# A change to a kernel

A Trainium2 kernel in raw Bass. Each change is traced through the code before it is run; then its result is given, and at the end why.

## The inputs

From the reference program:

~~~python
kernel_name = 'mk_conv_preact_d2_conv_nchw256_r2_41809a'
~~~

The reference program's inputs, by name, type and shape:

~~~text
x: float32 [16, 128, 32, 32]
L0_conv_g1: float32 [128]
L0_conv_w_qkv: float32 [384, 128]
L0_conv_mem_kv: float32 [2, 4, 32, 4]
L0_conv_w_out: float32 [128, 128]
L0_conv_b_out: float32 [128]
L0_conv_g2: float32 [128]
L1_conv_expert_weight: float32 [3, 128, 128, 3, 3]
L1_conv_rconv_w: float32 [16, 128]
L1_conv_rconv_b: float32 [16]
L1_conv_fc_w: float32 [384, 256]
L1_conv_fc_b: float32 [384]
~~~

## The kernel

This version passes the check below. Parts that the changes do not touch are left out, as marked.

~~~python
from contextlib import ExitStack
import concourse.bass as bass
from concourse import mybir
F32 = mybir.dt.float32
F32R = mybir.dt.float32r
ALU = mybir.AluOpType
ACT = mybir.ActivationFunctionType
AX = mybir.AxisListType
def attention_condconv_kernel(
    nc: bass.Bass,
    x: bass.AP,
    g1: bass.AP,
    w_qkv: bass.AP,
    mem_kv: bass.AP,
    w_out: bass.AP,
    b_out: bass.AP,
    g2: bass.AP,
    expert_weight: bass.AP,
    rconv_w: bass.AP,
    rconv_b: bass.AP,
    fc_w: bass.AP,
    fc_b: bass.AP,
    out: bass.AP,
):
    B, C, H, W = x.shape
    N = H * W
    NT = N // 128
    _, HEADS, DH, MEM = mem_kv.shape
    HID = HEADS * DH
    K, CO, _, KH, KW = expert_weight.shape
    TAPS = KH * KW
    RC = rconv_w.shape[0]
    SP = 4
    CELL = (H // SP) * (W // SP)
    RF = RC * SP * SP
    GC = C // 32
    HH = H // 2
    QKV = 3 * HID
    QK = 2 * HID
    CEXT = C + 2
    GN_EPS, NORM_MIN = 1e-5, 1e-12
    assert C == 128 and HID == 128 and CO == 128 and HH * W == 512 and RF <= 512 and B % 2 == 0
    x_d = x.rearrange("b c h w -> b c (h w)")
    out_d = out.rearrange("b c h w -> b c (h w)")
    ctx = ExitStack()
    with ctx:
        def sb(name, shape, dt=F32):
            return ctx.enter_context(nc.sbuf_tensor(name, shape, dt))
        def psum(name, shape):
            return ctx.enter_context(nc.psum_tensor(name, shape, F32))
        def sem(name):
            return ctx.enter_context(nc.semaphore(name))
# ... lines 53 to 73 left out
        expert_raw = sb("expert_raw", [128, K, C * TAPS])
        experts = sb("experts", [128, K, TAPS * CO])
        rconv_raw = sb("rconv_raw", [RC, C])
        rconv_t = sb("rconv_t", [128, RC])
# ... lines 78 to 132 left out
        gate_n = sb("gate_n", [128, K])
        w_second = sb("w_second", [128, TAPS * CO])
        w_full = sb("w_full", [128, TAPS * CO])
        w_hi = [sb(f"w_hi{p}", [128, TAPS, CO], F32R) for p in range(2)]
        w_lo = [sb(f"w_lo{p}", [128, TAPS, CO], F32R) for p in range(2)]
        img_hi = [sb(f"img_hi{p}", [128, H, W], F32R) for p in range(2)]
        img_lo = [sb(f"img_lo{p}", [128, H, W], F32R) for p in range(2)]
# ... lines 140 to 144 left out
        result = [spare[:, N * p:N * p + N] for p in range(2)]
        w_first = spare[:, 2 * N:2 * N + TAPS * CO]
        ps_conv = [psum(f"ps_conv{h}", [128, 512]) for h in range(2)]
        ps_qkv = [psum(f"ps_qkv{h}", [128, 512]) for h in range(2)]
        ps_y = psum("ps_y", [128, 1024])
# ... lines 150 to 158 left out
        setup_act = sem("setup_act")
        expert_tiles = sem("expert_tiles")
        experts_ready = [sem(f"experts_ready{n}") for n in range(2)]
        xa_loaded = [sem(f"xa_loaded{p}") for p in range(2)]
        xb_loaded = [sem(f"xb_loaded{p}") for p in range(2)]
# ... lines 164 to 249 left out
        def tile(t):
            return slice(128 * t, 128 * t + 128)
        def half(h):
            return slice(512 * h, 512 * h + 512)
        def image(flat):
            return flat.rearrange("p (h w) -> p h w", w=W)
        def within(b):
            return not isinstance(b, int) or b < B
        def past(b, n):
            return not isinstance(b, int) or b >= n
        def slot_count(b, p):
            return 8 * (b - p) + 16
        OLDEST = 4
        STEPS = B + 5
        FIRST, LAST = 9, B - 1
        def run_steps(eng, step):
            for t in range(-1, FIRST):
                step(t, t % 2)
            with eng.Fori(FIRST, LAST - 1, 2) as i:
                step(i, FIRST % 2)
                step(i + 1, 1 - FIRST % 2)
            for t in range(LAST, STEPS):
                step(t, t % 2)
        GAP = 3
        def columns(j):
            if not isinstance(j, int):
                return slice(0, 2)
            return slice(0 if j < B else 1, 2 if j >= GAP else 1)
        def turn(part, t, p, age):
            j = t - age
            if not isinstance(j, int) or 0 <= j < B + GAP:
                part(j, (p - age) % 2)
        def do(part, t, p, age, *args):
            b = t - age
            if not isinstance(b, int) or 0 <= b < B:
                part(b, (p - age) % 2, *args)
        def once(part, t, at, *args):
            if isinstance(t, int) and t == at:
                part(*args)
        block = ctx.enter_context(nc.Block())
        @block.sync
        def _(sp):
            def load_xa(b, p):
                if past(b, 2):
                    sp.wait_ge(x1_done, b - 1)
                    sp.wait_ge(x1_hi_done, b - 1)
                sp.dma_start(xa[p][:, :], x_d[b]).then_inc(xa_loaded[p], 16)
            def load_xb(b, p):
                if past(b, 2):
                    sp.wait_ge(x2_done, b - 1)
                sp.dma_start(xb[p][:, :], x_d[b]).then_inc(xb_loaded[p], 16)
            def store(b, p):
                sp.wait_ge(result_done, 2 * (b + 1))
                sp.dma_start(out_d[b], result[p]).then_inc(stored[p], 16)
            def flat(img):
                return img[:, :, :].bitcast(F32).rearrange("p h w -> p (h w)")
            def shift_images(b, p):
                sp.wait_ge(img_hi_done, b + 1)
                sp.dma_start(flat(left_hi[p])[:, 1:N], flat(img_hi[p])[:, 0:N - 1]).then_inc(shifted[p], 16)
                sp.dma_start(flat(right_hi[p])[:, 0:N - 1], flat(img_hi[p])[:, 1:N]).then_inc(shifted[p], 16)
                sp.wait_ge(img_lo_done, b + 1)
                sp.dma_start(flat(left_lo[p])[:, 1:N], flat(img_lo[p])[:, 0:N - 1]).then_inc(shifted[p], 16)
                sp.dma_start(flat(right_lo[p])[:, 0:N - 1], flat(img_lo[p])[:, 1:N]).then_inc(shifted[p], 16)
            def load_constants():
                sp.dma_start(wqkv_raw[:, :, :], w_qkv.rearrange("(s o) c -> o s c", s=3)).then_inc(consts_loaded, 16)
                sp.dma_start(g1_c[:, :], g1.rearrange("(c a) -> c a", a=1)).then_inc(consts_loaded, 16)
                sp.dma_start(mem_c[:, :, :], mem_kv.rearrange("s h d m -> (h d) s m")).then_inc(consts_loaded, 16)
                sp.dma_start(wout_raw[:, :], w_out).then_inc(consts_loaded, 16)
                sp.dma_start(bias_raw[:, :], b_out.rearrange("(a c) -> a c", a=1).to_broadcast((128, C))).then_inc(consts_loaded, 16)
                sp.dma_start(rconv_raw[:, :], rconv_w).then_inc(consts_loaded, 16)
            def load_late_constants():
                sp.dma_start(g2_c[:, :], g2.rearrange("(c a) -> c a", a=1)).then_inc(late_consts_loaded, 16)
                sp.dma_start(rconv_bias[:, :], rconv_b.rearrange("(a r) -> a r", a=1).to_broadcast((128, RC))).then_inc(late_consts_loaded, 16)
                sp.dma_start(fc[:, :, 0:RF], fc_w.rearrange("(k c) j -> c k j", k=K)).then_inc(late_consts_loaded, 16)
                sp.dma_start(fc[:, :, RF:RF + 1], fc_b.rearrange("(k c a) -> c k a", k=K, a=1), allow_slow_non_contiguous=True).then_inc(late_consts_loaded, 16)
                sp.dma_start(expert_raw[:, :, :], expert_weight.rearrange("k o c i j -> o k (c i j)")).then_inc(experts_loaded, 16)
            def step(t, p):
                once(load_late_constants, t, 1)
                once(load_constants, t, 0)
                do(load_xa, t, p, -1)
                do(load_xb, t, p, 2)
                do(shift_images, t, p, 3)
                do(store, t, p, 4)
            run_steps(sp, step)
            for p in range(2):
                sp.wait_ge(stored[p], 16 * (B // 2))
        CONSTS, LATE_CONSTS = 16 * 6, 16 * 4
        EXPERT_GROUPS = [(k, first, min(4, TAPS - first)) for k in range(K) for first in range(0, TAPS, 4)]
        EXPERT_FILLS = len(EXPERT_GROUPS)
# ... lines 339 to 376 left out
            def gn1_shift(b, p):
                pool.wait_ge(rstd_done, b + 1)
                nc.gpsimd.tensor_tensor(shift1[p][:, :], nmean[p][:, 0:1], rstd[p][:, 0:1], ALU.mult).then_inc(shift1_done, 1)
            def normalise1(b, p):
                pool.wait_ge(xa_loaded[p], slot_count(b, p))
                if past(b, 1):
                    pool.wait_ge(x1_lo_done, b)
                    pool.wait_ge(x_t_ps, 2 * b)
                pool.wait_ge(shift1_done, b + 1).then_inc(x1_started, 1)
                nc.gpsimd.tensor_scalar(x1[:, :], xa[p][:, :], rstd[p][:, 0:1], shift1[p][:, :], ALU.mult, ALU.add).then_inc(x1_done, 1)
            def low1(b, p):
                pool.wait_ge(x1_done, b + 1)
                pool.wait_ge(x1_hi_done, b + 1)
                if past(b, 1):
                    pool.wait_ge(qkv_ps, NT * b)
                nc.gpsimd.tensor_tensor(x1_lo[:, :], x1[:, :], x1_hi[:, :].bitcast(F32), ALU.subtract).then_inc(x1_lo_done, 1)
            def rms1(b, p):
                pool.wait_ge(ssq1_done, b + 1)
                if past(b, 1):
                    pool.wait_ge(qkv_done, NT * b)
                    pool.wait_ge(x_scaled_done, b)
                nc.gpsimd.tensor_tensor(scale1[:, :], ssq1[:, :], minus_half[:, :], ALU.pow).then_inc(scale1_done, 1)
            def x_scale(b, p):
                pool.wait_ge(x_nt_done, 2 * (b + 1))
                pool.wait_ge(scale1_done, b + 1)
                nc.gpsimd.tensor_tensor(x_nt[p][:, :, 0:C], x_nt[p][:, :, 0:C],
                                        scale1[:, :].unsqueeze(2).to_broadcast((128, NT, C)),
                                        ALU.mult).then_inc(x_scaled_done, 1)
            def q_normalise(b, p):
                pool.wait_ge(q_rsum_done, b + 1)
                nc.gpsimd.tensor_tensor(q_exp[:, :, :], q_exp[:, :, :],
                                        q_rsum[:, :].unsqueeze(2).to_broadcast((128, NT * HEADS, DH)),
                                        ALU.mult).then_inc(q_norm_done, 1)
            def rms2(b, p):
                pool.wait_ge(ssq2_done, b + 1)
                if past(b, 1):
                    pool.wait_ge(y_scaled_done, 2 * b)
                nc.gpsimd.tensor_tensor(scale2[:, :], ssq2[:, :], minus_half[:, :], ALU.pow).then_inc(scale2_done, 1)
# ... lines 415 to 424 left out
            def filters_low(b, p):
                pool.wait_ge(w_full_done, b + 1)
                pool.wait_ge(w_hi_done, b + 1)
                if past(b, 2):
                    pool.wait_ge(conv_ps, 2 * (b - 1))
                nc.gpsimd.tensor_tensor(w_lo[p][:, :, :].rearrange("p t o -> p (t o)"), w_full[:, :],
                                        w_hi[p][:, :, :].bitcast(F32).rearrange("p t o -> p (t o)"),
                                        ALU.subtract).then_inc(w_lo_done, 1)
            def image_edges(b, p):
                pool.wait_ge(shifted[p], 32 * (b - p) + 64)
                for img, column in ((left_hi, 0), (left_lo, 0), (right_hi, W - 1), (right_lo, W - 1)):
                    last = nc.gpsimd.tensor_tensor(img[p][:, :, column:column + 1], zeros[:, :].unsqueeze(2), zeros[:, :].unsqueeze(2), ALU.add)
                last.then_inc(edges_done, 1)
# ... lines 438 to 451 left out
        def _(act):
            act.wait_ge(setup_dve, 1)
            nc.scalar.activation(wqk_hi[:, :], wqkv_t[:, 0:QK], ACT.Copy).then_inc(setup_act, 1)
            def squares1(b, p, h):
                act.wait_ge(x_t_ps, 2 * b + h + 1)
                if past(b, 1):
                    act.wait_ge(ssq1_done, b)
                    act.wait_ge(ssq1_sum_done, 2 * b)
                for t in range(NT // 2 * h, NT // 2 * (h + 1)):
                    last = nc.scalar.activation(squares[:, tile(t)], ps_qkv[h][:, tile(t % (NT // 2))], ACT.Square,
                                                accum_out=ssq1_sum[:, t:t + 1])
                last.then_inc(ssq1_sum_done, 1)
            def x_copy(b, p, h):
                if past(b, 2):
                    act.wait_ge(k_x_ps, b - 1)
                act.wait_ge(ssq1_sum_done, 2 * b + h + 1)
                nc.scalar.activation(x_nt[p][:, NT // 2 * h:NT // 2 * (h + 1), 0:C],
                                     ps_qkv[h][:, :].rearrange("p (t c) -> p t c", c=C), ACT.Copy).then_inc(x_nt_done, 1)
            def high1(b, p):
                act.wait_ge(shift1_done, b + 1)
                act.wait_ge(xa_loaded[p], slot_count(b, p))
                if past(b, 1):
                    act.wait_ge(qkv_ps, NT * b)
                    act.wait_ge(x1_lo_done, b)
                nc.scalar.activation(x1_hi[:, :], xa[p][:, :], ACT.Identity, bias=shift1[p][:, :], scale=rstd[p][:, 0:1]).then_inc(x1_hi_done, 1)
            def qkv_evacuate(b, p, t):
                if t == 0:
                    act.wait_ge(scale1_done, b + 1)
                    if past(b, 1):
                        act.wait_ge(k_sub_done, b)
                        act.wait_ge(q_sub_done, b)
                act.wait_ge(qkv_ps, NT * b + t + 1)
                nc.scalar.activation(qk[:, t, :], ps_qkv[t % 2][:, 0:QK], ACT.Copy, scale=scale1[:, t:t + 1]).then_inc(qkv_done, 1)
            def memk_exponent(b, p):
                act.wait_ge(memk_sub_done, b + 1)
                nc.scalar.activation(memk_exp[0:MEM, :], memk_exp[0:MEM, :], ACT.Exp).then_inc(memk_exp_done, 1)
            def k_exponent(b, p):
                act.wait_ge(k_sub_done, b + 1)
                nc.scalar.activation(k_exp[:, :, :], k_exp[:, :, :], ACT.Exp).then_inc(k_exp_done, 1)
            def q_exponent(b, p):
                act.wait_ge(q_sub_done, b + 1)
                nc.scalar.activation(q_exp[:, :, :], q_exp[:, :, :], ACT.Exp).then_inc(q_exp_done, 1)
            def k_x_evacuate(b, p):
                act.wait_ge(k_x_ps, b + 1)
                if past(b, 1):
                    act.wait_ge(x_k_ps, b)
                    act.wait_ge(k_rsum_done, b)
                nc.scalar.activation(k_x[:, :], ps_att[:, 0:CEXT], ACT.Copy).then_inc(k_x_done, 1)
            def x_k_evacuate(b, p):
                act.wait_ge(x_k_ps, b + 1)
                if past(b, 1):
                    act.wait_ge(context_ps, b)
                nc.scalar.activation(x_k[:, :], ps_att[:, 0:HID], ACT.Copy).then_inc(x_k_done, 1)
            def q_evacuate(b, p, h):
                if past(b, 2):
                    act.wait_ge(y_ps, b - 1)
                act.wait_ge(q_t_ps, 2 * b + h + 1)
                nc.scalar.activation(q_t[p][:, half(h)], ps_y[:, half(h)], ACT.Copy).then_inc(q_t_done, 1)
            def squares2(b, p):
                act.wait_ge(y_ps, b + 1)
                if past(b, 1):
                    act.wait_ge(ssq2_done, b)
                    act.wait_ge(ssq2_sum_done, b)
                    act.wait_ge(y_t_ps, 2 * b)
                for t in range(NT):
                    last = nc.scalar.activation(y_scaled[:, t, :], ps_y[:, tile(t)], ACT.Square, accum_out=ssq2_sum[:, t:t + 1])
                last.then_inc(ssq2_sum_done, 1)
            def y_scale(b, p, h):
                act.wait_ge(scale2_done, b + 1)
                act.wait_ge(ssq2_sum_done, b + 1)
                for t in range(NT // 2 * h, NT // 2 * (h + 1)):
                    last = nc.scalar.activation(y_scaled[:, t, :], ps_y[:, tile(t)], ACT.Copy, scale=scale2[:, t:t + 1])
                last.then_inc(y_scaled_done, 1)
            def image_high(b, p):
                act.wait_ge(nmean_done, b + GAP + 1)
                if past(b, 2):
                    act.wait_ge(conv_ps, 2 * (b - 1))
                nc.scalar.activation(img_hi[p][:, :, :], image(x2[p][:, :]), ACT.Identity, bias=nmean[(p + GAP) % 2][:, 1:2]).then_inc(img_hi_done, 1)
            def gate_exponent(b, p):
                act.wait_ge(route_zr_done, b + 1)
                nc.scalar.activation(route_e[:, :], route_zr[:, :], ACT.Exp, scale=-1.0).then_inc(route_e_done, 1)
            def filters_first(b, p):
                if not past(b, 1):
                    act.wait_ge(experts_ready[0], (EXPERT_FILLS + 1) // 2)
                    act.wait_ge(experts_ready[1], EXPERT_FILLS // 2)
                act.wait_ge(gate_n_done, b + 1)
                if past(b, 1):
                    act.wait_ge(w_second_done, b)
                nc.scalar.activation(w_first, experts[:, 0, :], ACT.Copy, scale=gate_n[:, 0:1]).then_inc(w_first_done, 1)
            def filters_high(b, p):
                act.wait_ge(w_full_done, b + 1)
                if past(b, 2):
                    act.wait_ge(conv_ps, 2 * (b - 1))
                nc.scalar.activation(w_hi[p][:, :, :].rearrange("p t o -> p (t o)"), w_full[:, :], ACT.Copy).then_inc(w_hi_done, 1)
            def results(b, p, h):
                if not past(b, 1):
                    act.wait_ge(expert_tiles, EXPERT_FILLS)
                act.wait_ge(gmean2_done, b + 1)
                act.wait_ge(conv_ps, 2 * b + h + 1)
                if past(b, 2):
                    act.wait_ge(stored[p], slot_count(b - 2, p))
                nc.scalar.activation(result[p][:, half(h)], ps_conv[h][:, :], ACT.Identity, bias=gmean2[p][:, :]).then_inc(result_done, 1)
            def expert_evacuate(n):
                k, first, taps = EXPERT_GROUPS[n]
                act.wait_ge(expert_tiles, n + 1)
                nc.scalar.activation(experts[:, k, first * CO:(first + taps) * CO], ps_conv[n % 2][:, 0:taps * CO], ACT.Copy).then_inc(experts_ready[n % 2], 1)
            def step(t, p):
                do(gate_exponent, t, p, 4)
                do(qkv_evacuate, t, p, 2, 4)
                do(qkv_evacuate, t, p, 2, 5)
                do(filters_first, t, p, 4)
                do(qkv_evacuate, t, p, 2, 6)
                do(qkv_evacuate, t, p, 2, 7)
                do(results, t, p, 5, 0)
                once(expert_evacuate, t, 3, 6)
                once(expert_evacuate, t, 2, 4)
                do(filters_high, t, p, 4)
                do(q_exponent, t, p, 2)
                do(y_scale, t, p, 3, 0)
                do(y_scale, t, p, 3, 1)
                do(high1, t, p, 1)
                do(squares1, t, p, 1, 0)
                do(memk_exponent, t, p, 2)
                do(k_exponent, t, p, 2)
                do(squares1, t, p, 1, 1)
                do(x_copy, t, p, 1, 0)
                do(results, t, p, 5, 1)
                do(k_x_evacuate, t, p, 2)
                do(x_copy, t, p, 1, 1)
                do(x_k_evacuate, t, p, 2)
                do(q_evacuate, t, p, 2, 0)
                once(expert_evacuate, t, 1, 0)
                do(qkv_evacuate, t, p, 1, 0)
                once(expert_evacuate, t, 3, 8)
                do(qkv_evacuate, t, p, 1, 1)
                do(q_evacuate, t, p, 2, 1)
                do(image_high, t, p, 3)
                do(qkv_evacuate, t, p, 1, 2)
                do(qkv_evacuate, t, p, 1, 3)
                do(squares2, t, p, 2)
                once(expert_evacuate, t, 1, 2)
            run_steps(act, step)
        @block.vector
        def _(dve):
            v = nc.vector
            def constants():
                dve.wait_ge(consts_loaded, CONSTS)
                dve.wait_ge(setup_pe, 1)
                v.tensor_scalar(wqkv_t[:, :], ps_y[:, 0:QKV], g1_c[:, :], None, ALU.mult)
                v.tensor_copy(rconv_t[:, :], ps_y[:, 512:512 + RC]).then_inc(setup_dve, 1)
                dve.wait_ge(setup_act, 1)
                v.tensor_tensor(wqk_lo[:, :], wqkv_t[:, 0:QK], wqk_hi[:, :].bitcast(F32), ALU.subtract).then_inc(setup_dve, 1)
                dve.wait_ge(setup_pe, 2)
                v.tensor_copy(wout_t[:, :], ps_att[:, 0:C])
                v.tensor_copy(memk_t[:, :], ps_att[0:MEM, 128:256])
                v.tensor_copy(memv_t[0:MEM, :], ps_att[0:MEM, 256:384])
                v.tensor_scalar(bias_share[:, :], bias_raw[:, :], 1.0 / HEADS, None, ALU.mult)
                v.tensor_reduce(memk_max[:, :], mem_c[:, 0, :], AX.X, ALU.max).then_inc(setup_dve, 1)
                dve.wait_ge(setup_dve, 3)
            def gn1_stats(b, p):
                dve.wait_ge(xa_loaded[p], slot_count(b, p))
                if past(b, 1):
                    dve.wait_ge(meanvar1_done, b)
                for h in range(2):
                    last = v.bn_stats(stats1[:, h, :], xa[p][:, half(h)])
                last.then_inc(stats1_done, 1)
            def gn1_aggregate(b, p):
                if past(b, 1):
                    dve.wait_ge(gmean_ps, b)
                    dve.wait_ge(spread_done, b)
                dve.wait_ge(stats1_done, b + 1).then_inc(stats1_read, 1)
                v.bn_aggr(meanvar[:, 0, :], stats1[:, :, :].rearrange("p h s -> p (h s)")).then_inc(meanvar1_done, 1)
            def means(j, p):
                dve.wait_ge(gmean_ps, j + 1)
                if past(j, 2) and within(j - 2):
                    dve.wait_ge(shift1_done, j - 1)
                if past(j, 2 + GAP):
                    dve.wait_ge(img_hi_done, j - 1 - GAP)
                    dve.wait_ge(img_lo_done, j - 1 - GAP)
                c = columns(j)
                v.tensor_scalar(nmean[p][:, c], ps_stat[:, c], -1.0, None, ALU.mult).then_inc(nmean_done, 1)
            def differences(j, p):
                dve.wait_ge(nmean_done, j + 1)
                c = columns(j)
                v.tensor_tensor(dev[:, c], meanvar[:, c, 0], nmean[p][:, c], ALU.add).then_inc(dev_done, 1)
            def spreads(j, p):
                dve.wait_ge(dev_done, j + 1)
                if past(j, 1):
                    dve.wait_ge(gvar_ps, j)
                c = columns(j)
                for i in range(c.start, c.stop):
                    last = v.scalar_tensor_tensor(spread[:, i:i + 1], dev[:, i:i + 1], dev[:, i:i + 1], meanvar[:, i, 1:2], ALU.mult, ALU.add)
                last.then_inc(spread_done, 1)
            def variances(j, p):
                dve.wait_ge(gvar_ps, j + 1)
                if past(j, 1):
                    dve.wait_ge(rstd_done, j)
                c = columns(j)
                v.tensor_scalar(gvar[:, c], ps_stat[:, c], GN_EPS, None, ALU.add).then_inc(gvar_done, 1)
            def rms1(b, p):
                dve.wait_ge(ssq1_sum_done, 2 * (b + 1))
                if past(b, 1):
                    dve.wait_ge(scale1_done, b)
                v.tensor_scalar(ssq1[:, :], ssq1_sum[:, :], 1.0 / C, NORM_MIN ** 2 / C, ALU.mult, ALU.max).then_inc(ssq1_done, 1)
            def k_halves(b, p):
                dve.wait_ge(qkv_done, NT * (b + 1))
                if past(b, 1):
                    dve.wait_ge(k_quarter_done, b)
                k = qk[:, :, HID:2 * HID]
                v.tensor_tensor(k_half[:, :, :], k[:, 0:NT // 2, :], k[:, NT // 2:NT, :], ALU.max).then_inc(k_half_done, 1)
            def k_quarters(b, p):
                dve.wait_ge(k_half_done, b + 1)
                if past(b, 1):
                    dve.wait_ge(k_part_done, b)
                v.tensor_tensor(k_quarter[:, :, :], k_half[:, 0:NT // 4, :], k_half[:, NT // 4:NT // 2, :], ALU.max).then_inc(k_quarter_done, 1)
            def k_partial_max(b, p):
                dve.wait_ge(k_quarter_done, b + 1)
                if past(b, 1):
                    dve.wait_ge(k_part_ps, b)
                v.tensor_tensor(k_max_part[:, :], k_quarter[:, 0, :], k_quarter[:, 1, :], ALU.max).then_inc(k_part_done, 1)
            def k_maximum(b, p):
                dve.wait_ge(k_part_ps, b + 1)
                if past(b, 1):
                    dve.wait_ge(k_max_all_done, b)
                v.tensor_reduce(k_max[:, :], ps_att[:, 0:128], AX.X, ALU.max).then_inc(k_max_done, 1)
            def k_maximum_all(b, p):
                dve.wait_ge(k_max_done, b + 1)
                if past(b, 1):
                    dve.wait_ge(k_shift_ps, b)
                v.tensor_scalar(k_max_all[:, :], k_max[:, :], memk_max[:, :], None, ALU.max).then_inc(k_max_all_done, 1)
            def k_subtract(b, p):
                dve.wait_ge(k_shift_ps, b + 1)
                if past(b, 1):
                    dve.wait_ge(context_ps, b)
                v.tensor_tensor(memk_exp[0:MEM, :], memk_t[:, :], ps_att[0:MEM, 0:HID], ALU.subtract).then_inc(memk_sub_done, 1)
                v.tensor_tensor(k_exp[:, :, :], qk[:, :, HID:2 * HID],
                                ps_att[:, 0:HID].unsqueeze(1).to_broadcast((128, NT, HID)), ALU.subtract).then_inc(k_sub_done, 1)
            def q_maximum(b, p):
                q = qk[:, :, 0:HID].rearrange("p t (h d) -> p t h d", h=HEADS)
                dve.wait_ge(qkv_done, NT * (b + 1))
                if past(b, 1):
                    dve.wait_ge(q_sub_done, b)
                v.tensor_reduce(q_max[:, :].rearrange("p (t h) -> p t h", h=HEADS), q, AX.X, ALU.max).then_inc(q_max_done, 1)
            def q_subtract(b, p):
                q = qk[:, :, 0:HID].rearrange("p t (h d) -> p t h d", h=HEADS)
                dve.wait_ge(q_max_done, b + 1)
                if past(b, 1):
                    dve.wait_ge(q_t_ps, 2 * b)
                v.tensor_tensor(q_exp[:, :, :].rearrange("p (t h) d -> p t h d", h=HEADS), q,
                                q_max[:, :].rearrange("p (t h) -> p t h", h=HEADS).unsqueeze(3).to_broadcast((128, NT, HEADS, DH)),
                                ALU.subtract).then_inc(q_sub_done, 1)
            def q_sums(b, p):
                dve.wait_ge(q_exp_done, b + 1)
                if past(b, 1):
                    dve.wait_ge(q_rsum_done, b)
                v.tensor_reduce(q_sum[:, :], q_exp[:, :, :], AX.X, ALU.add).then_inc(q_sum_done, 1)
            def q_reciprocal(b, p):
                dve.wait_ge(q_sum_done, b + 1)
                if past(b, 1):
                    dve.wait_ge(q_norm_done, b)
                v.reciprocal(q_rsum[:, :], q_sum[:, :]).then_inc(q_rsum_done, 1)
            def k_sums(b, p):
                dve.wait_ge(k_x_done, b + 1)
                if past(b, 1):
                    dve.wait_ge(mix_done, b)
                v.reciprocal(k_rsum[:, :], k_x[:, C:C + 1]).then_inc(k_rsum_done, 1)
            def context_mask(b, p):
                dve.wait_ge(context_ps, b + 1)
                if past(b, 1):
                    dve.wait_ge(mix_ps, b)
                v.tensor_tensor(context[:, :], ps_att[:, 0:HID], head_mask[:, :], ALU.mult).then_inc(context_done, 1)
            def mix_evacuate(b, p):
                dve.wait_ge(mix_ps, b + 1)
                dve.wait_ge(k_rsum_done, b + 1)
                if past(b, 2):
                    dve.wait_ge(y_ps, b - 1)
                v.scalar_tensor_tensor(mix[p][:, :], ps_att[:, 0:C], k_rsum[:, :], bias_share[:, :], ALU.mult, ALU.add).then_inc(mix_done, 1)
            def rms2_mean(b, p):
                dve.wait_ge(ssq2_sum_done, b + 1)
                if past(b, 1):
                    dve.wait_ge(scale2_done, b)
                v.tensor_scalar(ssq2[:, :], ssq2_sum[:, :], 1.0 / C, NORM_MIN ** 2 / C, ALU.mult, ALU.max).then_inc(ssq2_done, 1)
            def residual1(b, p):
                if not past(b, 1):
                    dve.wait_ge(late_consts_loaded, LATE_CONSTS)
                dve.wait_ge(y_t_ps, 2 * (b + 1))
                dve.wait_ge(xb_loaded[p], slot_count(b, p))
                if past(b, 2):
                    dve.wait_ge(img_hi_done, b - 1)
                    dve.wait_ge(img_lo_done, b - 1)
                    dve.wait_ge(pooled_done, b - 1)
                v.scalar_tensor_tensor(x2[p][:, :], ps_y[:, :], g2_c[:, :], xb[p][:, :], ALU.mult, ALU.add).then_inc(x2_done, 1)
            def gn2_stats(b, p):
                dve.wait_ge(x2_done, b + 1)
                if past(b, 1):
                    dve.wait_ge(meanvar2_done, b)
                for h in range(2):
                    last = v.bn_stats(stats2[:, h, :], x2[p][:, half(h)])
                last.then_inc(stats2_done, 1)
            def gn2_aggregate(b, p):
                if past(b, 1):
                    dve.wait_ge(gmean_ps, b + GAP)
                    dve.wait_ge(spread_done, b + GAP)
                dve.wait_ge(stats2_done, b + 1).then_inc(stats2_read, 1)
                v.bn_aggr(meanvar[:, 1, :], stats2[:, :, :].rearrange("p h s -> p (h s)")).then_inc(meanvar2_done, 1)
            def gn2_pool(b, p):
                dve.wait_ge(x2_done, b + 1)
                if past(b, 1):
                    dve.wait_ge(pooled_c_done, b)
                v.tensor_reduce(pooled[:, :].rearrange("p (i j) -> p i j", j=SP),
                                x2[p][:, :].rearrange("p (i a j b) -> p i j a b", i=SP, j=SP, b=W // SP), AX.XY, ALU.add).then_inc(pooled_done, 1)
            def gn2_centre(b, p):
                dve.wait_ge(nmean_done, b + GAP + 1)
                dve.wait_ge(pooled_done, b + 1)
                if past(b, 1):
                    dve.wait_ge(route_prod_done, b)
                v.tensor_scalar(pooled_c[:, :], pooled[:, :], 1.0 / CELL, nmean[(p + GAP) % 2][:, 1:2], ALU.mult, ALU.add).then_inc(pooled_c_done, 1)
            def image_low(b, p):
                dve.wait_ge(nmean_done, b + GAP + 1)
                dve.wait_ge(img_hi_done, b + 1)
                if past(b, 2):
                    dve.wait_ge(conv_ps, 2 * (b - 1))
                v.scalar_tensor_tensor(img_lo[p][:, :, :], image(x2[p][:, :]), nmean[(p + GAP) % 2][:, 1:2],
                                       img_hi[p][:, :, :].bitcast(F32), ALU.add, ALU.subtract).then_inc(img_lo_done, 1)
            def route_bias(b, p):
                dve.wait_ge(route_y_ps, b + 1)
                if past(b, 1):
                    dve.wait_ge(route_sum_done, b)
                v.tensor_tensor(route_y[:, 0:RF].rearrange("p (r s) -> p r s", s=SP * SP),
                                ps_stat[:, 0:RF].rearrange("p (r s) -> p r s", s=SP * SP),
                                rconv_bias[:, :].unsqueeze(2).to_broadcast((128, RC, SP * SP)), ALU.add).then_inc(route_y_done, 1)
            def route_sums(b, p):
                dve.wait_ge(route_y_done, b + 1)
                if past(b, 1):
                    dve.wait_ge(route_sum_done, b)
                    dve.wait_ge(route_zr_done, b)
                for k in range(K):
                    last = v.scalar_tensor_tensor(route_terms[:, k, :], route_y[:, :], 0.0, fc[:, k, :], ALU.max, ALU.mult,
                                                  accum_out=route_sum[:, k:k + 1])
                last.then_inc(route_sum_done, 1)
            def route_relu(b, p):
                dve.wait_ge(route_sum_done, b + 1)
                if past(b, 1):
                    dve.wait_ge(route_e_done, b)
                v.tensor_scalar(route_zr[:, :], route_sum[:, :], 0.0, None, ALU.max).then_inc(route_zr_done, 1)
            def gate_sum(b, p):
                dve.wait_ge(route_e_done, b + 1)
                if past(b, 1):
                    dve.wait_ge(gate_done, b)
                v.tensor_scalar(route_d[:, :], route_e[:, :], 1.0, None, ALU.add).then_inc(route_d_done, 1)
            def gate_reciprocal(b, p):
                dve.wait_ge(route_d_done, b + 1)
                if past(b, 1):
                    dve.wait_ge(gate_n_done, b)
                v.reciprocal(gate[:, :], route_d[:, :]).then_inc(gate_done, 1)
            def gate_scale(b, p):
                dve.wait_ge(gate_done, b + 1)
                dve.wait_ge(rstd_done, b + GAP + 1)
                if past(b, 1):
                    dve.wait_ge(w_full_done, b)
                    dve.wait_ge(w_first_done, b)
                v.tensor_scalar(gate_n[:, :], gate[:, :], rstd[(p + GAP) % 2][:, 1:2], None, ALU.mult).then_inc(gate_n_done, 1)
            def expert_evacuate(n):
                k, first, taps = EXPERT_GROUPS[n]
                dve.wait_ge(expert_tiles, n + 1)
                v.tensor_copy(experts[:, k, first * CO:(first + taps) * CO], ps_conv[n % 2][:, 0:taps * CO]).then_inc(experts_ready[n % 2], 1)
            def filters_second(b, p):
                if not past(b, 1):
                    dve.wait_ge(experts_ready[0], (EXPERT_FILLS + 1) // 2)
                    dve.wait_ge(experts_ready[1], EXPERT_FILLS // 2)
                dve.wait_ge(gate_n_done, b + 1)
                dve.wait_ge(w_first_done, b + 1)
                if past(b, 1):
                    dve.wait_ge(w_full_done, b)
                v.scalar_tensor_tensor(w_second[:, :], experts[:, 1, :], gate_n[:, 1:2], w_first, ALU.mult, ALU.add).then_inc(w_second_done, 1)
            def filters_third(b, p):
                dve.wait_ge(w_second_done, b + 1)
                if past(b, 1):
                    dve.wait_ge(w_hi_done, b)
                    dve.wait_ge(w_lo_done, b)
                v.scalar_tensor_tensor(w_full[:, :], experts[:, 2, :], gate_n[:, 2:3], w_second[:, :], ALU.mult, ALU.add).then_inc(w_taps_done, 1)
            def filters_centre(b, p):
                dve.wait_ge(w_taps_done, b + 1)
                centre = w_full[:, CO * (TAPS // 2):CO * (TAPS // 2 + 1)]
                v.tensor_tensor(centre, centre, ident[:, :], ALU.add).then_inc(w_full_done, 1)
            def gn2_mean(b, p):
                dve.wait_ge(nmean_done, b + GAP + 1)
                if past(b, 2):
                    dve.wait_ge(result_done, 2 * (b - 1))
                v.tensor_scalar(gmean2[p][:, :], nmean[(p + GAP) % 2][:, 1:2], -1.0, None, ALU.mult).then_inc(gmean2_done, 1)
            def step(t, p):
                do(q_subtract, t, p, 2)
                do(k_maximum, t, p, 2)
                do(k_maximum_all, t, p, 2)
                do(k_subtract, t, p, 2)
                do(q_sums, t, p, 2)
                do(q_reciprocal, t, p, 2)
                do(residual1, t, p, 3)
                do(gn2_stats, t, p, 3)
                do(rms1, t, p, 1)
                do(gn2_aggregate, t, p, 3)
                do(gn2_pool, t, p, 3)
                turn(means, t, p, 0)
                do(k_sums, t, p, 2)
                turn(differences, t, p, 0)
                do(gn2_centre, t, p, 3)
                turn(spreads, t, p, 0)
                do(context_mask, t, p, 2)
                turn(variances, t, p, 0)
                do(mix_evacuate, t, p, 2)
                once(expert_evacuate, t, 1, 1)
                do(gn2_mean, t, p, 4)
                once(constants, t, 0)
                do(gn1_stats, t, p, -1)
                once(expert_evacuate, t, 3, 7)
                do(route_bias, t, p, 3)
                once(expert_evacuate, t, 2, 5)
                do(route_sums, t, p, 3)
                do(route_relu, t, p, 3)
                do(rms2_mean, t, p, 2)
                do(gate_sum, t, p, 3)
                do(gate_reciprocal, t, p, 3)
                do(gate_scale, t, p, 3)
                do(image_low, t, p, 3)
                do(gn1_aggregate, t, p, -1)
                do(filters_second, t, p, 3)
                once(expert_evacuate, t, 1, 3)
                do(k_halves, t, p, 1)
                do(filters_third, t, p, 3)
                do(q_maximum, t, p, 1)
                do(k_quarters, t, p, 1)
                do(filters_centre, t, p, 3)
                do(k_partial_max, t, p, 1)
            run_steps(dve, step)
        @block.tensor
        def _(pe):
            mm = nc.tensor.matmul
            tr = nc.tensor.transpose
            def constants():
                pe.wait_ge(pool_consts, 1)
                pe.wait_ge(consts_loaded, CONSTS)
                for s in range(3):
                    tr(ps_y[:, tile(s)], wqkv_raw[:, s, :], ident[:, :])
                tr(ps_y[:, 512:512 + RC], rconv_raw[:, :], ident[0:RC, 0:RC]).then_inc(setup_pe, 1)
                tr(ps_att[:, 0:C], wout_raw[:, :], ident[:, :])
                tr(ps_att[0:MEM, 128:256], mem_c[:, 0, :], ident[:, :])
                tr(ps_att[0:MEM, 256:384], mem_c[:, 1, :], ident[:, :]).then_inc(setup_pe, 1)
                pe.wait_ge(setup_dve, 3)
            def expert_transpose(n):
                k, first, taps = EXPERT_GROUPS[n]
                if n == 0:
                    pe.wait_ge(experts_loaded, 16)
                if n >= 2:
                    pe.wait_ge(experts_ready[n % 2], n // 2)
                by_tap = expert_raw[:, k, :].rearrange("o (c t) -> o t c", t=TAPS)
                for tap in range(first, first + taps):
                    last = tr(ps_conv[n % 2][:, tile(tap - first)], by_tap[:, tap, :], ident[:, :])
                last.then_inc(expert_tiles, 1)
            def group_means(j, p):
                if not past(j, 1):
                    pe.wait_ge(pool_consts, 1)
                if within(j):
                    pe.wait_ge(meanvar1_done, j + 1)
                if past(j, GAP):
                    pe.wait_ge(meanvar2_done, j + 1 - GAP)
                if past(j, GAP + 1):
                    pe.wait_ge(route_y_done, j - GAP)
                elif past(j, 1):
                    pe.wait_ge(gvar_done, j)
                c = columns(j)
                mm(ps_stat[:, c], group_avg[:, :], meanvar[:, c, 0], start=True, stop=True).then_inc(gmean_ps, 1)
            def group_variances(j, p):
                pe.wait_ge(spread_done, j + 1)
                c = columns(j)
                mm(ps_stat[:, c], group_avg[:, :], spread[:, c], start=True, stop=True).then_inc(gvar_ps, 1)
            def x_transpose(b, p, h):
                pe.wait_ge(x1_done, b + 1)
                if past(b, 1):
                    pe.wait_ge(qkv_done, NT * b)
                for t in range(NT // 2):
                    last = tr(ps_qkv[h][:, tile(t)], x1[:, tile(NT // 2 * h + t)], ident[:, :])
                last.then_inc(x_t_ps, 1)
            def project(b, p, t):
                if t == 0:
                    pe.wait_ge(x1_lo_done, b + 1)
                    pe.wait_ge(x1_hi_done, b + 1)
                if t < 2:
                    pe.wait_ge(x_nt_done, 2 * b + t + 1)
                if t >= 2:
                    pe.wait_ge(qkv_done, NT * b + t - 1)
                o = ps_qkv[t % 2][:, 0:QK]
                mm(o, x1_hi[:, tile(t)], wqk_hi[:, :], start=True, stop=False)
                mm(o, x1_hi[:, tile(t)], wqk_lo[:, :], start=False, stop=False)
                mm(o, x1_lo[:, tile(t)], wqk_hi[:, :], start=False, stop=True).then_inc(qkv_ps, 1)
            def k_part_transpose(b, p):
                pe.wait_ge(k_part_done, b + 1)
                if past(b, 1):
                    pe.wait_ge(mix_done, b)
                tr(ps_att[:, 0:128], k_max_part[:, :], ident[:, :]).then_inc(k_part_ps, 1)
            def k_shift(b, p):
                pe.wait_ge(k_max_all_done, b + 1)
                mm(ps_att[:, 0:HID], k_max_all[:, :].to_broadcast((128, 128)), ident[:, :], start=True, stop=True).then_inc(k_shift_ps, 1)
            def key_contexts(b, p):
                pe.wait_ge(memk_exp_done, b + 1)
                pe.wait_ge(k_exp_done, b + 1)
                pe.wait_ge(x_scaled_done, b + 1)
                mm(ps_att[:, 0:CEXT], memk_exp[:, :], mem_ones[:, :], start=True, stop=False)
                for t in range(NT):
                    last = mm(ps_att[:, 0:CEXT], k_exp[:, t, :], x_nt[p][:, t, :], start=False, stop=(t == NT - 1))
                last.then_inc(k_x_ps, 1)
            def key_context_transpose(b, p):
                pe.wait_ge(k_x_done, b + 1)
                tr(ps_att[:, 0:HID], k_x[:, 0:C], ident[:, :]).then_inc(x_k_ps, 1)
            def contexts(b, p):
                pe.wait_ge(x_k_done, b + 1)
                mm(ps_att[:, 0:HID], memv_t[:, :], memk_exp[:, :], start=True, stop=False)
                mm(ps_att[:, 0:HID], wqkv_t[:, QK:QKV], x_k[:, :], start=False, stop=True).then_inc(context_ps, 1)
            def mixes(b, p):
                pe.wait_ge(context_done, b + 1)
                mm(ps_att[:, 0:C], context[:, :], wout_t[:, :], start=True, stop=True).then_inc(mix_ps, 1)
            def q_transpose(b, p, h):
                pe.wait_ge(q_norm_done, b + 1)
                if past(b, 1):
                    pe.wait_ge(x2_done, b)
                for t in range(NT // 2):
                    tt = NT // 2 * h + t
                    last = tr(ps_y[:, tile(tt)], q_exp[:, HEADS * tt:HEADS * (tt + 1), :].rearrange("p h d -> p (h d)"), ident[:, :])
                last.then_inc(q_t_ps, 1)
            def outputs(b, p):
                pe.wait_ge(mix_done, b + 1)
                pe.wait_ge(q_t_done, 2 * (b + 1))
                if past(b, 1):
                    pe.wait_ge(x2_done, b)
                for t in range(NT):
                    last = mm(ps_y[:, tile(t)], q_t[p][:, tile(t)], mix[p][:, :], start=True, stop=True)
                last.then_inc(y_ps, 1)
            def y_transpose(b, p, h):
                pe.wait_ge(y_scaled_done, 2 * b + h + 1)
                for t in range(NT // 2 * h, NT // 2 * (h + 1)):
                    last = tr(ps_y[:, tile(t)], y_scaled[:, t, :], ident[:, :])
                last.then_inc(y_t_ps, 1)
            def routing(b, p):
                pe.wait_ge(route_prod_done, b + 1)
                pe.wait_ge(rstd_done, b + GAP + 1)
                mm(ps_stat[:, 0:RF], rstd[(p + GAP) % 2][:, 1:2].to_broadcast((128, 128)), route_prod[:, :, :].rearrange("p r s -> p (r s)"),
                   start=True, stop=True).then_inc(route_y_ps, 1)
            TAP_ORDER = [TAPS // 2] + [tap for tap in range(TAPS) if tap != TAPS // 2]
            def convolution(b, p):
                pe.wait_ge(w_lo_done, b + 1)
                pe.wait_ge(img_lo_done, b + 1)
                pe.wait_ge(img_hi_done, b + 1)
                pe.wait_ge(edges_done, b + 1)
                for h in range(2):
                    if past(b, 1):
                        pe.wait_ge(result_done, 2 * (b - 1) + h + 1)
                    n = 0
                    for tap in TAP_ORDER:
                        down = tap // KW - 1
                        top, bottom = max(HH * h, -down), min(HH * (h + 1), H - down)
                        hi, lo = ((left_hi, left_lo), (img_hi, img_lo), (right_hi, right_lo))[tap % KW]
                        into = ps_conv[h][:, W * (top - HH * h):W * (bottom - HH * h)]
                        for weight, pixels in ((w_hi[p], hi[p]), (w_hi[p], lo[p]), (w_lo[p], hi[p])):
                            last = mm(into, weight[:, tap, :], pixels[:, top + down:bottom + down, :],
                                      start=(n == 0), stop=(n == 3 * TAPS - 1))
                            n += 1
                            if n == 3 * TAPS:
                                last.then_inc(conv_ps, 1)
                            yield
            def step(t, p):
                convolving = not isinstance(t, int) or OLDEST <= t < OLDEST + B
                products = convolution(t - OLDEST, (p - OLDEST) % 2) if convolving else iter(())
                def conv(n):
                    for _ in range(n):
                        next(products, None)
                conv(1)
                once(expert_transpose, t, 2, 6)
                conv(3)
                once(expert_transpose, t, 3, 8)
                conv(2)
                do(key_contexts, t, p, 2)
                do(project, t, p, 1, 0)
                conv(2)
                do(q_transpose, t, p, 2, 0)
                do(key_context_transpose, t, p, 2)
                turn(group_means, t, p, 0)
                do(q_transpose, t, p, 2, 1)
                do(contexts, t, p, 2)
                once(expert_transpose, t, 1, 1)
                do(project, t, p, 1, 1)
                conv(1)
                turn(group_variances, t, p, 0)
                do(mixes, t, p, 2)
                do(project, t, p, 1, 2)
                conv(1)
                do(project, t, p, 1, 3)
                do(outputs, t, p, 2)
                once(expert_transpose, t, 1, 2)
                do(routing, t, p, 3)
                conv(4)
                do(project, t, p, 1, 4)
                once(constants, t, 0)
                conv(1)
                do(project, t, p, 1, 5)
                conv(1)
                once(expert_transpose, t, 1, 3)
                conv(6)
                do(project, t, p, 1, 6)
                conv(1)
                do(project, t, p, 1, 7)
                conv(5)
                once(expert_transpose, t, 1, 4)
                once(expert_transpose, t, 1, 5)
                conv(1)
                once(expert_transpose, t, 2, 7)
                conv(14)
                once(expert_transpose, t, 0, 0)
                do(x_transpose, t, p, 0, 0)
                do(x_transpose, t, p, 0, 1)
                do(k_part_transpose, t, p, 1)
                conv(5)
                do(k_shift, t, p, 1)
                conv(5)
                do(y_transpose, t, p, 2, 0)
                do(y_transpose, t, p, 2, 1)
                conv(1)
            run_steps(pe, step)
_INS = ['x', 'L0_conv_g1', 'L0_conv_w_qkv', 'L0_conv_mem_kv', 'L0_conv_w_out', 'L0_conv_b_out', 'L0_conv_g2',
        'L1_conv_expert_weight', 'L1_conv_rconv_w', 'L1_conv_rconv_b', 'L1_conv_fc_w', 'L1_conv_fc_b']
def kernel(**inputs):
    import numpy as _np
    import concourse.bacc as _bacc
    from concourse import mybir as _mybir
    from concourse.bass_utils import run_bass_kernel_spmd as _run
    nc = _bacc.Bacc("TRN2", target_bir_lowering=False, num_devices=1)
    arrays, args = {}, []
    for name in _INS:
        a = _np.ascontiguousarray(inputs[name])
        arrays[f"in_{name}_dram"] = a
        args.append(nc.dram_tensor(f"in_{name}_dram", a.shape, _mybir.dt.from_np(a.dtype), kind="ExternalInput").ap())
    shape = inputs["x"].shape
    args.append(nc.dram_tensor("out_0_dram", shape, _mybir.dt.float32, kind="ExternalOutput").ap())
    attention_condconv_kernel(nc, *args)
    r = _run(nc, [arrays], core_ids=[0])
    return r.results[0]["out_0_dram"]
~~~

## The check

Each version is built for the chip and then run in the instruction-level simulator with its race detector on. The run must end, and the outputs must be finite and agree with the reference within bounds. A version can fail by a data race, a semaphore race, a deadlock, NaN or inf, wrong values, a read of memory that it has not written, or a refusal by the build. The simulator fills memory that was never written with NaN and refuses most reads of bytes that still belong to an earlier tile. The race detector takes semaphore waits and drains, with what follows from them, as order. Queue order serves between TensorE's matmuls and transposes, except in the row-tile case below; on another engine it does not order a compute instruction's write after an earlier compute instruction's read, whatever the distance. It also counts as data races, when nothing orders them, two engines on one PSUM bank and 32-partition quadrant, reads included; two matmuls from different row tiles of one tiling mode into one bank and quadrant; and two Pool instructions in which different Q7 cores both read or both write the same 16 partitions, the cores being counted from each operand's start partition. A wait on an engine's compute instruction covers its earlier compute instructions. Most reads of SBUF or PSUM bytes last written under another tensor's name are refused, padding included.

## Change 1, to the kernel above

~~~diff
--- before.py
+++ after.py
@@ -563,8 +563,8 @@
                 do(qkv_evacuate, t, p, 2, 6)
                 do(qkv_evacuate, t, p, 2, 7)
                 do(results, t, p, 5, 0)
-                once(expert_evacuate, t, 3, 6)
                 once(expert_evacuate, t, 2, 4)
+                once(expert_evacuate, t, 2, 5)
                 do(filters_high, t, p, 4)
                 do(q_exponent, t, p, 2)
                 do(y_scale, t, p, 3, 0)
@@ -581,15 +581,19 @@
                 do(x_k_evacuate, t, p, 2)
                 do(q_evacuate, t, p, 2, 0)
                 once(expert_evacuate, t, 1, 0)
+                once(expert_evacuate, t, 1, 1)
                 do(qkv_evacuate, t, p, 1, 0)
-                once(expert_evacuate, t, 3, 8)
                 do(qkv_evacuate, t, p, 1, 1)
                 do(q_evacuate, t, p, 2, 1)
                 do(image_high, t, p, 3)
+                once(expert_evacuate, t, 2, 6)
+                once(expert_evacuate, t, 2, 7)
+                once(expert_evacuate, t, 2, 8)
                 do(qkv_evacuate, t, p, 1, 2)
                 do(qkv_evacuate, t, p, 1, 3)
                 do(squares2, t, p, 2)
                 once(expert_evacuate, t, 1, 2)
+                once(expert_evacuate, t, 1, 3)
             run_steps(act, step)
         @block.vector
         def _(dve):
@@ -811,10 +815,6 @@
                     dve.wait_ge(w_full_done, b)
                     dve.wait_ge(w_first_done, b)
                 v.tensor_scalar(gate_n[:, :], gate[:, :], rstd[(p + GAP) % 2][:, 1:2], None, ALU.mult).then_inc(gate_n_done, 1)
-            def expert_evacuate(n):
-                k, first, taps = EXPERT_GROUPS[n]
-                dve.wait_ge(expert_tiles, n + 1)
-                v.tensor_copy(experts[:, k, first * CO:(first + taps) * CO], ps_conv[n % 2][:, 0:taps * CO]).then_inc(experts_ready[n % 2], 1)
             def filters_second(b, p):
                 if not past(b, 1):
                     dve.wait_ge(experts_ready[0], (EXPERT_FILLS + 1) // 2)
@@ -859,13 +859,10 @@
                 do(context_mask, t, p, 2)
                 turn(variances, t, p, 0)
                 do(mix_evacuate, t, p, 2)
-                once(expert_evacuate, t, 1, 1)
                 do(gn2_mean, t, p, 4)
                 once(constants, t, 0)
                 do(gn1_stats, t, p, -1)
-                once(expert_evacuate, t, 3, 7)
                 do(route_bias, t, p, 3)
-                once(expert_evacuate, t, 2, 5)
                 do(route_sums, t, p, 3)
                 do(route_relu, t, p, 3)
                 do(rms2_mean, t, p, 2)
@@ -875,7 +872,6 @@
                 do(image_low, t, p, 3)
                 do(gn1_aggregate, t, p, -1)
                 do(filters_second, t, p, 3)
-                once(expert_evacuate, t, 1, 3)
                 do(k_halves, t, p, 1)
                 do(filters_third, t, p, 3)
                 do(q_maximum, t, p, 1)
@@ -1024,9 +1020,7 @@
                     for _ in range(n):
                         next(products, None)
                 conv(1)
-                once(expert_transpose, t, 2, 6)
                 conv(3)
-                once(expert_transpose, t, 3, 8)
                 conv(2)
                 do(key_contexts, t, p, 2)
                 do(project, t, p, 1, 0)
@@ -1036,35 +1030,37 @@
                 turn(group_means, t, p, 0)
                 do(q_transpose, t, p, 2, 1)
                 do(contexts, t, p, 2)
-                once(expert_transpose, t, 1, 1)
+                once(expert_transpose, t, 2, 6)
+                once(expert_transpose, t, 2, 7)
                 do(project, t, p, 1, 1)
                 conv(1)
                 turn(group_variances, t, p, 0)
                 do(mixes, t, p, 2)
+                once(expert_transpose, t, 1, 0)
+                once(expert_transpose, t, 1, 1)
                 do(project, t, p, 1, 2)
                 conv(1)
                 do(project, t, p, 1, 3)
                 do(outputs, t, p, 2)
+                do(routing, t, p, 3)
                 once(expert_transpose, t, 1, 2)
-                do(routing, t, p, 3)
+                once(expert_transpose, t, 1, 3)
                 conv(4)
                 do(project, t, p, 1, 4)
                 once(constants, t, 0)
                 conv(1)
                 do(project, t, p, 1, 5)
                 conv(1)
-                once(expert_transpose, t, 1, 3)
                 conv(6)
                 do(project, t, p, 1, 6)
                 conv(1)
                 do(project, t, p, 1, 7)
-                conv(5)
                 once(expert_transpose, t, 1, 4)
                 once(expert_transpose, t, 1, 5)
+                once(expert_transpose, t, 2, 8)
+                conv(5)
                 conv(1)
-                once(expert_transpose, t, 2, 7)
                 conv(14)
-                once(expert_transpose, t, 0, 0)
                 do(x_transpose, t, p, 0, 0)
                 do(x_transpose, t, p, 0, 1)
                 do(k_part_transpose, t, p, 1)
~~~

### Trace

1. The hunks in order.
 - ACT step, top: `expert_evacuate` 6 at t=3 is removed, and 5 at t=2 follows 4. Touches `experts`, `ps_conv[0..1]`, `expert_tiles`, `experts_ready`.
 - ACT step, middle: 1 at t=1 follows 0; 8 at t=3 is removed; 6, 7, 8 at t=2 stand between `image_high` and `qkv_evacuate(..., 1, 2)`; 3 at t=1 follows 2 at the end.
 - DVE: the `expert_evacuate` definition and its calls 1, 3, 5, 7 are removed.
 - PE: transposes 6 (t=2) and 8 (t=3) leave the top; 6 and 7 at t=2 come after `contexts`; 0 and 1 at t=1 come after `mixes`; 2 and 3 at t=1 after `routing`; 4, 5 (t=1) and 8 (t=2) after `project(...,7)`; `conv(5)` moves below them; 0 at t=0 is removed.

2. Constants. `HH * W == 512` gives N = 1024 and NT = 8. `filters_third` uses expert index 2 and `tap // KW - 1` covers three rows, so K = 3 and TAPS = 9. Each expert gives groups (0,4), (4,4), (8,1); EXPERT_FILLS = 9, n = 0..8. Fills 0,2,4,6,8 use `ps_conv[0]`; 1,3,5,7 use `ps_conv[1]`. The largest fill is 4 tiles of 128 columns, one 512-column bank.

3. Does the ACT evacuation keep operands legal and the counts right? ACT reads PSUM and writes SBUF in F32 with `ACT.Copy`, as fill 0 already did. `experts_ready[0]` still ends at 5 and `experts_ready[1]` at 4, which match `(EXPERT_FILLS + 1) // 2` and `EXPERT_FILLS // 2` in `filters_first` and `filters_second`. Closed.

4. Could two PE writes overtake an evacuation? `if n >= 2: pe.wait_ge(experts_ready[n % 2], n // 2)`: fill 2 waits for `experts_ready[0]` >= 1, fill 3 for `experts_ready[1]` >= 1, fill 8 for `experts_ready[0]` >= 4. Each count is met by the evacuation of the previous fill in that bank. All increments now come from ACT, in order. Closed by that line.

5. Does fill 0 have its data at t=1? `if n == 0: pe.wait_ge(experts_loaded, 16)`; SP starts that DMA in `load_late_constants` at its t=1, and what stands before it on SP is constants, `load_xa` for b = 0, 1 without waits (`past(b, 2)` is false) . Closed.

6. Step t=1, queues by hand. PE has project(0,0), project(0,1), transposes 0 and 1, then project(0,2), which waits for `qkv_done` >= 1. ACT has evacuations 0 and 1, needing `expert_tiles` 1 and 2, then qkv_evacuate(0,0). The transposes stand ahead of project(0,2), so ACT proceeds. Transposes 2 and 3 need `experts_ready` 1 and 1, already given. project(0,4) needs `qkv_done` >= 3, from qkv_evacuate(0,2), which ACT has ahead of evacuations 2 and 3. project(0,5) needs 4, also ahead. No cycle.

7. From t=1 into t=2. ACT evacuates 2 and 3 (`expert_tiles` 3 and 4, already issued by PE), then runs qkv_evacuate(0,4) to (0,7). project(0,6) needs `qkv_done` >= 5 and project(0,7) needs 6, met by qkv_evacuate(0,4) and (0,5). PE then issues transposes 4 and 5, needing `experts_ready` 2 and 2, met. ACT's evacuations 4 and 5 want `expert_tiles` 5 and 6. x_transpose(1) wants `qkv_done` >= 8, whose four evacuations stand before evacuation 4 on ACT. No cycle.

8. Step t=2, first part. PE reaches transposes 6 and 7 after `contexts` for b=0, with `experts_ready[0]` >= 3 and `experts_ready[1]` >= 3, given by evacuations 4 and 5 earlier on ACT. `contexts(0)` needs `x_k_done`, from `x_k_evacuate`, which ACT has ahead of its evacuation 6. Closed.

9. Step t=2, second part: can ACT get past evacuation 8? ACT's order is qkv_evacuate(1,0), qkv_evacuate(1,1), q_evacuate(0,1), evacuations 6, 7, 8, qkv_evacuate(1,2), qkv_evacuate(1,3). Evacuation 8 executes `act.wait_ge(expert_tiles, n + 1)`, that is 9. Only `last.then_inc(expert_tiles, 1)` of transposes 0..8 raises it, so 9 needs transpose 8.
 PE's order at t=2 after transposes 6 and 7 is project(1,1), mixes(0), project(1,2), project(1,3), outputs(0), project(1,4), 5, 6, 7, and only then `once(expert_transpose, t, 2, 8)`.
 project(1,4) executes `pe.wait_ge(qkv_done, NT * b + t - 1)` = 8 + 3 = 11. Before it `qkv_done` holds 8 from b=0 plus 2 from qkv_evacuate(1,0) and (1,1), so 10. The eleventh increment is qkv_evacuate(1,2), which sits on ACT behind evacuation 8.

10. Could anything break that cycle? `qkv_done` is raised in `qkv_evacuate` alone among the printed lines, on ACT; TensorE transposes and matmuls complete in program order and PE's wait holds what follows it, so transpose 8 cannot go ahead of project(1,4). The Trainium skill's PSUM page calls ScalarE's queue strict FIFO, so qkv_evacuate(1,2) cannot pass the wait in evacuation 8. The calls are at static t=2, run in the unrolled `range(-1, FIRST)`, so each `once` fires. The omitted `step` of another engine cannot raise these counts without lines of its own; the cycle stands on printed lines: `expert_tiles` stays at 8, `qkv_done` at 10.

11. Remaining places. Removing the DVE evacuations leaves no DVE wait missing, because `filters_second` waits for both `experts_ready` semaphores. `convolution(0)` at t=4 reaches `ps_conv` only after `w_lo_done`, which follows the filters. `results` waits for `expert_tiles` at EXPERT_FILLS. Moving `conv(5)` next to `conv(1)` leaves the product count unchanged. No race is seen before the stop.

12. Weighing. The only fault found is the cycle of step 9: PE at project(1,4) waits for qkv_evacuate(1,2); ACT at evacuation 8 waits for transpose 8, queued after project(1,7). It does not depend on timing and is met at t=2 on every schedule. The forecast is a deadlock.

Verdict before the run: it deadlocks (chance of passing: 2 in 100).

### Result

The version deadlocked.

~~~text
DeadlockException: Deadlock detected!
simulate(): machine quiescent with 45 timeline(s) still parked — deadlock:
  core 0 I-2286: parked on SemWait { wait: SyncWait { sync_type: semaphore, id: 173, ant_name: Some("ssq2_sum_done"), wait_mode: sem_ge_imm, wait_value: Some(1), wait_reg: None }, receive_overhead_ns: 7 }
  core 0 I-335: parked on SemWait { wait: SyncWait { sync_type: semaphore, id: 174, ant_name: Some("ssq2_done"), wait_mode: sem_ge_imm, wait_value: Some(1), wait_reg: None }, receive_overhead_ns: 35 }
  core 0 I-3962: parked on SemWait { wait: SyncWait { sync_type: semaphore, id: 141, ant_name: Some("qkv_done"), wait_mode: sem_ge_imm, wait_value: Some(11), wait_reg: None }, receive_overhead_ns: 29 }
[cut]
~~~

## Why change 1 failed

Another version passed the same check. Against the failing version:

~~~diff
--- before.py
+++ after.py
@@ -565,6 +565,7 @@
                 do(results, t, p, 5, 0)
                 once(expert_evacuate, t, 2, 4)
                 once(expert_evacuate, t, 2, 5)
+                once(expert_evacuate, t, 3, 8)
                 do(filters_high, t, p, 4)
                 do(q_exponent, t, p, 2)
                 do(y_scale, t, p, 3, 0)
@@ -588,7 +589,6 @@
                 do(image_high, t, p, 3)
                 once(expert_evacuate, t, 2, 6)
                 once(expert_evacuate, t, 2, 7)
-                once(expert_evacuate, t, 2, 8)
                 do(qkv_evacuate, t, p, 1, 2)
                 do(qkv_evacuate, t, p, 1, 3)
                 do(squares2, t, p, 2)
~~~

In step 2 ScalarE runs `once(expert_evacuate, t, 2, 8)` before `do(qkv_evacuate, t, p, 1, 2)`. That evacuation executes `act.wait_ge(expert_tiles, n + 1)`, which is 9. Only transpose 8 can supply the ninth increment, and TensorE has it after `do(project, t, p, 1, 7)` of the same step.

TensorE stops earlier, at project(1,4): `pe.wait_ge(qkv_done, NT * b + t - 1)` is 8 + 4 - 1 = 11. By then `qkv_done` is 8 for the first image plus 2, and the eleventh increment is qkv_evacuate(1,2), behind evacuation 8. The message shows I-3962 parked on `qkv_done` 11. The waits for `ssq2_sum_done` 1 and `ssq2_done` 1 are likely knock-on: `squares2` also stands behind evacuation 8.

The deciding rule comes from the code: a wait holds its in-order queue, and each side's increment lies behind the other's wait. The repair moves evacuation 8 to step 3, after qkv_evacuate(1,2) to (1,7), so TensorE reaches transpose 8. This cures the cycle. In the first passing kernel transpose 8 stood at the top of step 3, before that step's `project`.

A chip would hang too: the Trainium skill's page on hangs names unsatisfiable semaphore waits as a cause (not run on a chip).

The trace in hindsight. Step 9 decided it: 9 wanted on `expert_tiles` with 8 given, 11 wanted on `qkv_done` with 10 given, and step 10 showed that neither queue can pass its wait. The message's parked wait for 11 confirms the TensorE side; evacuation 8's own wait does not appear in the printed part of the message, so that side rests on the code. Steps 6 to 8, that everything up to transposes 6 and 7 proceeds, are borne out, since project(1,4) was reached. The pass of the other version, with only evacuation 8 moved, agrees with step 11 that no other fault is met. Step 10 mentions the left-out `step` but does not depend on it.

To carry over. When evacuations and the transposes that feed them are re-placed in two in-order queues, check for each one that its producer's place in the other queue is not behind a wait which needs work queued after the evacuation; compare the semaphore values at both waits.
